# A change to a kernel

A Trainium2 kernel in raw Bass. Each change is traced through the code before it is run; then its result is given, and at the end why.

## The inputs

The reference program's inputs, by name, type and shape:

~~~text
L0_attn_x: float32 [8, 1024, 256]
L0_attn_conv1_w: float32 [1024, 1, 5]
L0_attn_conv1_b: float32 [1024]
L0_attn_conv2_w: float32 [256, 4, 5]
L0_attn_conv2_b: float32 [256]
L0_attn_ln0_g: float32 [256]
L0_attn_ln0_b: float32 [256]
L0_attn_Wq: float32 [4, 256, 256]
L0_attn_bq: float32 [4, 256]
L0_attn_Wk: float32 [4, 256, 256]
L0_attn_bk: float32 [4, 256]
L0_attn_Wv: float32 [4, 256, 256]
L0_attn_bv: float32 [4, 256]
L0_attn_lnA_g: float32 [4, 256]
L0_attn_lnA_b: float32 [4, 256]
L0_attn_W1: float32 [256, 1024]
L0_attn_b1: float32 [1024]
L0_attn_W2: float32 [1024, 256]
L0_attn_b2: float32 [256]
L0_attn_ln2_g: float32 [256]
L0_attn_ln2_b: float32 [256]
L0_ffn_fc1_A: float32 [64, 256, 64]
L0_ffn_fc1_B: float32 [64, 64, 1024]
L0_ffn_fc2_A: float32 [64, 1024, 64]
L0_ffn_fc2_B: float32 [64, 64, 256]
L0_ffn_fc1_logits: float32 [64]
L0_ffn_fc2_logits: float32 [64]
~~~

## The kernel

This version passes the check below. Parts that the changes do not touch are left out, as marked.

~~~python
import concourse.bass as bass
from concourse import mybir
from contextlib import ExitStack
F32 = mybir.dt.float32
F32R = mybir.dt.float32r
U32 = mybir.dt.uint32
I32 = mybir.dt.int32
ALU = mybir.AluOpType
ACT = mybir.ActivationFunctionType
P = 128
ENGINES = ("tensor", "vector", "scalar", "gpsimd", "sync")
class Stage:
    def __init__(self, nc, ctx, label):
        self.nc, self.ctx, self.label = nc, ctx, label
# ... lines 15 to 18 left out
    def do(self, engine, make, done=None, after=(), dma=None, apart=False):
        if done is not None:
            if engine not in self.sem:
                self.sem[engine] = self.ctx.enter_context(self.nc.semaphore(f"{self.label}_{engine}"))
# ... lines 23 to 26 left out
        if dma is not None:
            if dma not in self.dma_sem:
                tag = "_".join(str(x) for x in dma) if isinstance(dma, tuple) else dma
# ... lines 30 to 36 left out
        self.queue[engine].append((make, done, after, dma, apart))
# ... lines 38 to 50 left out
    def emit(self, engine, eng, iteration, where_is=None, ops=None):
        seen = {}
        for make, done, after, dma, apart in (self.queue[engine] if ops is None else ops):
            waited = False
            for item in after:
                if isinstance(item, At):
# ... lines 57 to 63 left out
                elif isinstance(item, Prev):
# ... lines 65 to 84 left out
class Prev:
    def __init__(self, name):
        self.name = name
class At:
    def __init__(self, stage, name, iteration):
        self.stage, self.name, self.iteration = stage, name, iteration
# ... lines 91 to 107 left out
def mm3(parts):
    def make(e):
        for out, (wh, wl), (xh, xl), start, stop in parts:
            e.matmul(out, wh, xh, start=start, stop=False)
            e.matmul(out, wh, xl, start=False, stop=False)
            last = e.matmul(out, wl, xh, start=False, stop=stop)
        return last
    return make
def conv_phase(nc, x, bands1, bands2, conv1_b, conv2_b, ln0, eye, h0, comp, tri, w_col, picks):
    B, N, H = x.shape
    S, W, TAPS_AHEAD = 4, 8, 2
    G = N // S
    MT = G // P
    CP = H // 32
    TILES = MT * S
    LANES = 2
    HB = 4
    xg = x.rearrange("b (g s) c -> b g s c", s=S)
    ctx = ExitStack()
    with ctx:
        sb = lambda n, s, d=F32: ctx.enter_context(nc.sbuf_tensor(n, s, d))
        pb = lambda n, s: ctx.enter_context(nc.psum_tensor(n, s, F32))
        band1 = sb("band1", [P, CP * HB * P])
        band1_hi = sb("band1_hi", [P, CP * HB, P], F32R)
        band1_lo = sb("band1_lo", [P, CP * HB, P], F32R)
        band2 = sb("band2", [P, CP * HB, 3, 32])
        bias1 = sb("bias1", [P, CP * HB])
        bias2 = sb("bias2", [P, CP])
# ... lines 136 to 139 left out
        xw = [sb(f"xw{l}", [P, MT, W, H]) for l in range(LANES)]
# ... lines 141 to 143 left out
        hidden = sb("hidden", [P, 2, HB, G + 2])
        convT = sb("convT", [P, 2, G])
# ... lines 146 to 155 left out
        setup = Stage(nc, ctx, "convset")
        work = Stage(nc, ctx, "conv")
        tail = Stage(nc, ctx, "convtail")
        PARTS = 4
        width = CP * HB * P // PARTS
        setup.do("scalar", lambda e: e.dma_start(identity[:, :], eye), dma="identity")
        setup.do("scalar", lambda e: e.dma_start(bias1[:, :], conv1_b), dma="bias1")
        half2 = CP * HB * 3 * 32 // 2
        flat2 = band2[:, :, :, :].rearrange("p b d n -> p (b d n)")
        for dst, src, n, k in ((band1, bands1, width, 0), (flat2, bands2, half2, 0), (band1, bands1, width, 1),
                               (flat2, bands2, half2, 1), (band1, bands1, width, 2), (band1, bands1, width, 3)):
            cols = slice(k * n, (k + 1) * n)
            setup.do("scalar", lambda e, d=dst, s=src, c=cols: e.dma_start(d[:, c], s[:, c]),
                     dma=("band1" if src is bands1 else "band2", k),
                     after=[At(work, ("x", 0), 0)] if (dst is flat2 or k) else [])
# ... lines 171 to 182 left out
        for l in range(LANES):
            setup.do("gpsimd", lambda e, l=l: e.memset(xw[l][:, 0, 0:2, :], 0.0), done=("pad0", l))
            setup.do("gpsimd", lambda e, l=l: e.memset(xw[l][:, MT - 1, W - 2:W, :], 0.0), done=("pad1", l))
        setup.do("gpsimd", lambda e: e.memset(hidden[:, :, :, 0:1], 0.0), done="pad2")
        setup.do("gpsimd", lambda e: e.memset(hidden[:, :, :, G + 1:G + 2], 0.0), done="pad3")
        def load(l, reg):
# ... lines 189 to 191 left out
            def copy(p0, p1, mt, w0, w1, s0, g0):
# ... lines 193 to 195 left out
                free = [Prev(("x_read", l)), Prev(("x_sent", l))]
                work.do(q, make, dma=("x", l), after=free + [At(setup, ("pad0", l), 0), At(setup, ("pad1", l), 0)])
# ... lines 198 to 211 left out
        steps = [(l, cp) for l in range(LANES) for cp in range(CP)]
        n_steps = len(steps)
        def earlier(kind, n, ring):
            return [(kind, n - ring)] if n >= ring else [Prev((kind, n - ring + n_steps))]
        def to_channels(n):
            l, cp = steps[n]
            bank = xt_ps[n % 2]
            for mt in range(MT):
                work.do("gpsimd", lambda e, mt=mt: e.tensor_copy(
                    xr[:, n % 2, :, mt, :].rearrange("p a (w c) -> p w a c", w=W),
                    xw[l][:, mt, :, 32 * cp:32 * cp + 32].rearrange("p w (a c) -> p w a c", a=2)),
                    done=("xr", n) if mt == MT - 1 else None,
                    after=[("x", l)] + earlier("xt", n, 2))
            for cg in range(2):
                for mt in range(MT):
                    last = cg == 1 and mt == MT - 1
                    work.do("tensor", lambda e, cg=cg, mt=mt: e.transpose(
                        bank[:, cg, mt * P:(mt + 1) * P], xr[:, n % 2, cg, mt, :], identity[:, :]),
                        done=("xt", n) if last else None,
                        after=[("xr", n), At(setup, "identity", 0)] + earlier("xt_lo", n, 2))
            r = n % 2
            flat = lambda t: t[:, :, :].rearrange("p a g -> p (a g)")
            hi = xt_hi[:, r, :, :].rearrange("p a g -> p (a g)")
            lo = xt_lo[:, r, :, :].rearrange("p a g -> p (a g)")
            work.do("scalar", lambda e: e.activation(hi, flat(bank), ACT.Copy), done=("xt_hi", n),
                    after=[("xt", n)] + earlier("conv1", n, 2))
            work.do("vector", lambda e: e.tensor_tensor(lo, flat(bank), hi.bitcast(F32), ALU.subtract),
                    done=("xt_lo", n), after=[("xt_hi", n)])
        def conv1(n):
            l, cp = steps[n]
            r = n % 2
            for cg in range(2):
                k = 2 * n + cg
                bank = hid_ps[k % 3]
                parts = [(bank[:, j, :], (band1_hi[:, 4 * cp + 2 * cg + j, :], band1_lo[:, 4 * cp + 2 * cg + j, :]),
                          (xt_hi[:, r, cg, :], xt_lo[:, r, cg, :]), True, True) for j in range(2)]
                free = [("hidden", k - 3)] if k >= 3 else [Prev(("hidden", k - 3 + 2 * n_steps))]
                work.do("tensor", mm3(parts), done=("hid", k),
                        after=[("xt_lo", n), At(setup, ("lo", cp * PARTS // CP), 0)] + free)
                if cg == 1:
                    work.event[("conv1", n)] = work.event[("hid", k)]
                for j in range(2):
                    blk = 2 * cg + j
                    work.do("scalar", lambda e, j=j, blk=blk, bank=bank: e.activation(
                        hidden[:, r, blk, 1:1 + G], bank[:, j, :], ACT.Gelu,
                        bias=bias1[:, 4 * cp + blk:4 * cp + blk + 1]),
                        done=("hidden", k) if j else None,
                        after=[("hid", k), At(setup, "bias1", 0)] + earlier("conv", n, 2))
        def conv2(n):
            l, cp = steps[n]
            r = n % 2
            for d in range(3):
                for blk in range(HB):
                    work.do("tensor", mm(conv_ps[32 * blk:32 * blk + 32, 0:G], band2[:, 4 * cp + blk, d, :],
                                         hidden[:, r, blk, d:d + G], d == 0, d == 2),
                            done=("conv", n) if d == 2 and blk == HB - 1 else None,
                            after=[("hidden", 2 * n + 1), At(setup, ("band2", 2 * cp // CP), 0), At(setup, "pad2", 0), At(setup, "pad3", 0)] + earlier("convT", n, 1))
            work.do("vector", lambda e: e.tensor_scalar(convT[:, r, :], conv_ps[:, 0:G], bias2[:, cp:cp + 1], None,
                                                        ALU.add),
                    done=("convT", n), after=[("conv", n), At(setup, "small", 0)] + earlier("back", n, 2))
        def to_tokens(n):
            l, cp = steps[n]
            r = n % 2
            bank = back_ps[r]
            for mt in range(MT):
                work.do("tensor", lambda e, mt=mt: e.transpose(bank[:, mt, :], convT[:, r, mt * P:(mt + 1) * P],
                                                               identity[:, :]),
                        done=("back", n) if mt == MT - 1 else None,
                        after=[("convT", n)] + earlier("y", n, 2))
            for mt in range(MT):
                ins = bank[:, mt, :].rearrange("p (j s c) -> p j s c", j=4, s=S)
                res = xw[l][:, mt, 2:2 + S, 32 * cp:32 * cp + 32].rearrange("p s (j c) -> p j s c", j=4)
                out = y[l][:, mt * S:(mt + 1) * S, 32 * cp:32 * cp + 32].rearrange("p s (j c) -> p j s c", j=4)
                work.do("vector", lambda e, i=ins, q=res, o=out: e.tensor_tensor(o, i, q, ALU.add),
                        done=("y", n) if mt == MT - 1 else None,
                        after=[("back", n), At(tail, ("ln", 1), "iteration before") if l else Prev(("ln", 0))])
            if cp == CP - 1:
                work.event[("x_read", l)] = work.event[("y", n)]
                work.event[("x_sent", l)] = work.event[("xr", n)]
        def finish(l):
            stage = (work, tail)[l]
            last = ("y", (l + 1) * CP - 1)
            return layernorm_pieces(
                stage, l, [y[l][:, t, :] for t in range(TILES)], [h[l][:, t, :] for t in range(TILES)],
                stats[:, l], moments[:, l], var_eps[:, l], rstd[:, l], minus_half, 1e-12, gain[:, :], shift[:, :],
                ready=[At(work, last, "same iteration") if l else last], free=[Prev(("h0", l))], done=("ln", l),
                first=[At(setup, "small", 0), At(setup, "half", 0)], step=TILES // 2)
# ... lines 299 to 310 left out
        for n in range(n_steps + 3):
# ... lines 312 to 319 left out
            if n - 3 >= CP and pieces:
                pieces.pop(0)()
            if 1 <= n <= 7:
                marks.append({e: len(work.queue[e]) for e in ENGINES})
# ... lines 324 to 326 left out
        for piece in pieces:
            before = {e: len(tail.queue[e]) for e in ENGINES if e != "sync"}
            piece()
            parts.append({e: tail.queue[e][before[e]:] for e in before})
        (store_0,), (store_1,) = work.queue["sync"], tail.queue["sync"]
        loads = []
        for l in range(LANES):
            work.queue["sync"] = []
            load(l, reg)
            loads.append(work.queue["sync"])
# ... lines 337 to 341 left out
        with nc.Block() as block:
            def body(name):
# ... lines 344 to 346 left out
                def steps(eng, i, first=False):
                    at = 0
                    for mark, part in zip(marks, parts):
                        put(eng, work, i, work.queue[name][at:mark[name]])
                        at = mark[name]
# ... lines 352 to 373 left out
                def program(eng):
# ... lines 375 to 383 left out
                        return
                    steps(eng, 0, first=True)
                    with eng.Fori(1, trips) as i:
                        steps(eng, i)
                    for part in parts:
                        put(eng, tail, trips - 1, part[name])
                return program
            for name in ENGINES:
                getattr_block(block, name)(body(name))
def attention_phase(nc, h_in, h_out, T, H, wqkv, rows, bq, bk, rope, tables):
    B = h_in.shape[0]
    L = wqkv.shape[0] - 1
    TILES = T // P
    DUOS = TILES // 2
    CB = H // P
    NH = 16
    HD = H // NH
    HB = P // HD
    LANES = 2
    TQ = 512
    QH = T // TQ
    BV, GAIN, SHIFT = range(3)
    ROWS = 3
    HT = TILES // QH
    ctx = ExitStack()
    with ctx:
# ... lines 410 to 426 left out
        ones = sb("onesB", [P, P])
# ... lines 428 to 431 left out
        hT_hi = sb("hT_hi", [P, CB, T], F32R)
        hT_lo = sb("hT_lo", [P, CB, T], F32R)
        gkT = sb("gkT", [P, CB, T])
        k_sums = sb("k_sums", [P, QH, CB])
# ... lines 436 to 443 left out
        G = sb("G", [P, CB, H + 1])
# ... lines 445 to 461 left out
        setup = Stage(nc, ctx, "attset")
        pair = Stage(nc, ctx, "attpair")
# ... lines 464 to 480 left out
        setup.do("gpsimd", lambda e: e.memset(ones[:, :], 1.0), done="ones")
        for s in range(LANES):
            setup.do("gpsimd", lambda e, s=s: e.memset(h[s][:, :, H:H + 1], 1.0), done=("ones", s))
        setup.do("vector", lambda e: e.tensor_tensor(w_lo[:, :, :], w_raw[:, :, :], w_hi[:, :, :].bitcast(F32),
                                                     ALU.subtract), done="w_lo", after=["w_hi"])
        first, consts = [At(setup, "first", 0)], [At(setup, "consts", 0)]
        k_tables = [At(setup, "cos_k", 0), At(setup, "sin_k", 0)]
        q_tables = [At(setup, "cos_q", 0), At(setup, "sin_q", 0)]
        w_now = [Prev("w_next"), At(setup, "w_lo", 0)]
        the_ones = [At(setup, "ones", 0)]
        def row(which, at=0, n=H):
            return lambda e: vec[:, bass.ds(reg[e][1] * (ROWS * H) + (which * H + at), n)]
        batch = lambda e, h, s: h[bass.ds(reg[e][0] * LANES + s, 1)].rearrange("a p (t c) -> (a p) t c", c=H)
        pair.do("sync", lambda e: e.dma_start(h_next[:, :, :], batch(e, h_in, 0)), dma="next",
                after=[Prev(("h", 0)), Prev(("hT", 0, QH - 1, CB - 1))])
        pair.do("sync", lambda e: e.dma_start(h[1][:, :, 0:H], batch(e, h_in, 1)), dma=("h", 1), after=[Prev(("sent", 1))])
        pair.do("gpsimd", lambda e: e.tensor_copy(h[0][:, :, 0:H], h_next[:, :, :]), done=("h", 0),
                after=["next", Prev(("sent", 0)), At(lay, ("hT", 0, QH - 1, CB - 1), "layer before")])
        def other(kind, s, *rest):
            return (kind, 0, *rest) if s else Prev((kind, 1, *rest))
        def split_h(s, half, stage=None, blocks=range(CB)):
            tok = slice(half * TQ, (half + 1) * TQ)
            stage = stage or lay
            for cb in blocks:
                if stage is pair:
                    b = half * CB + cb
                    bank, free = banks.tensors[b], LastUse(lay, banks, b, "layer before")
                    ready, used = ["next"], At(lay, ("q", 1, CB * QH - 1), "layer before")
                else:
                    bank, free = banks.take(("hT_lo", s, half, cb))
                    ready = [At(pair, ("h", s), "pair")] + [Prev(("ln", s, half)) if s else ("ln", s, half)]
                    used = ("q", 1 - s, CB * QH - 1)
                src = h_next if stage is pair else h[s]
# ... lines 514 to 519 left out
                stage.do("vector", lambda e, cb=cb, bank=bank: e.tensor_tensor(
                    hT_lo[:, cb, tok], bank[:, :], hT_hi[:, cb, tok].bitcast(F32), ALU.subtract),
                    done=("hT_lo", s, half, cb), after=[("hT_hi", s, half, cb)])
        def between(pieces, n=2):
            for _ in range(min(n, len(pieces))):
                pieces.pop(0)()
        def project(s, half, which, col, bias, dst, used, sums=None, small=()):
            tok = slice(half * TQ, (half + 1) * TQ)
            for db in range(CB):
                k = half * CB + db
                c = slice(col + db * P, col + (db + 1) * P)
                bank, free = banks.take(("g" + which, s, k))
                parts = [(bank[:, :], (w_hi[:, cb, c], w_lo[:, cb, c]), (hT_hi[:, cb, tok], hT_lo[:, cb, tok]),
                          cb == 0, cb == CB - 1) for cb in range(CB)]
                ready = [free, *w_now] + (
                    [("hT_lo", s, half, CB - 1)] if s else
                    [Prev(("hT_lo", s, half, CB - 1)), At(pair, ("hT_lo", s, QH - 1, CB - 1), "pair")])
                for cb in range(CB):
                    lay.do("tensor", mm3(parts[cb:cb + 1]), done=(which, s, k) if cb == CB - 1 else None, after=ready)
                    between(small, 5)
                def make(e, db=db, bank=bank):
                    kw = {} if sums is None else {"accum_out": sums[:, half, db:db + 1]}
                    return e.activation(dst[:, db, tok], bank[:, :], ACT.Gelu,
                                        bias=bias[:, bass.ds(reg[e][1] * CB + db, 1)], **kw)
                lay.do("scalar", make, done=("g" + which, s, k), after=[(which, s, k)] + used + first, apart=True)
        def keys(s, half, small=()):
            project(s, half, "k", H, bks, gkT, [other("kt", s, DUOS - 1), other("km", s)], k_sums, small)
        def queries(s, half):
            project(s, half, "q", 0, bqs, gT[s], [Prev(("out", s, DUOS - 1))])
        def rotate_q(s, half):
            tok = slice(half * TQ, (half + 1) * TQ)
            for db in range(CB):
                k = half * CB + db
                for nm, dst, tab in (("qc", qc[s], cos_q), ("qs", qs[s], sin_q)):
                    lay.do("vector", lambda e, dst=dst, tab=tab, db=db: e.scalar_tensor_tensor(
                        dst[:, db, tok], gT[s][:, db, tok], 0.21, tab[:, db, tok], ALU.add, ALU.mult),
                        done=(nm, s, k), after=[("gq", s, k), Prev(("out", s, DUOS - 1))] + q_tables)
# ... lines 557 to 578 left out
        def gram(s, u, small=()):
            r = u % 2
            for t in range(2):
                for db in range(CB):
                    lay.do("tensor", mm(g_ps[db][:, 0:H + 1], kr[:, r, t * H + db * P:t * H + (db + 1) * P],
                                        h[s][:, 2 * u + t, :], u == 0 and t == 0, u == DUOS - 1 and t == 1),
                           done=("G", s, u) if t == 1 and db == CB - 1 else None,
                           after=[("kr", s, u), At(setup, ("ones", s), 0), At(pair, ("h", s), "pair"),
                                  other("G_out", s), other("cst", s)])
                    between(small)
        def k_mean(s):
            lay.do("vector", lambda e: e.tensor_tensor(km_sum[:, :], k_sums[:, 0, :], k_sums[:, 1, :], ALU.add),
                   done=("km_sum", s), after=[("gk", s, CB * QH - 1)])
            lay.do("vector", lambda e: e.tensor_scalar(km[:, :], km_sum[:, :], 1.0 / T, 0.21, ALU.mult, ALU.add),
                   done=("km", s), after=[("km_sum", s)])
            for db in range(CB):
                lay.do("vector", lambda e, db=db: e.tensor_scalar(kmb[:, s, db, :], head_mask[:, :], km[:, db:db + 1], None,
                                                                  ALU.mult), done=("kmb", s) if db == CB - 1 else None,
                       after=[("km", s), Prev(("D", s))] + consts)
            lay.do("vector", lambda e: e.tensor_scalar(c21[:, :, :], kmb[:, s, :, :], 0.21, 1e-6 / P, ALU.mult, ALU.add),
                   done=("c21", s), after=[("kmb", s), other("cst_ps", s)])
        def denominators(s):
            bank = g_ps[0]
            ready = [("gq", s, CB * QH - 1), ("kmb", s), ("c21", s), ("G_out", s)]
            pieces = []
            for db in range(CB):
                pieces.append(lambda db=db: lay.do("tensor", mm(
                    bank[:, TILES * NH + db * HB:TILES * NH + (db + 1) * HB], ones[:, :], c21[:, db, :]),
                    done=("cst_ps", s) if db == CB - 1 else None, after=ready))
            for t in range(TILES):
                for db in range(CB):
                    pieces.append(lambda t=t, db=db: lay.do("tensor", mm(
# ... lines 611 to 620 left out
            pieces.append(invert)
# ... lines 622 to 635 left out
        def key_value(s):
            for db in range(CB):
                for cb in range(CB):
                    lay.do("tensor", mm(m_ps[:, db * P:(db + 1) * P], GT[:, cb, db * P:(db + 1) * P],
                                        wv[:, cb, db * P:(db + 1) * P], cb == 0, cb == CB - 1),
                           done=("kv_ps", s) if db == CB - 1 and cb == CB - 1 else None, after=[("GT", s), Prev("wv"), At(setup, "wv0", 0)])
# ... lines 642 to 646 left out
            lay.do("vector", lambda e: e.tensor_tensor(kv[:, s, :, :], kv_raw[:, :, :], mask, ALU.mult),
                   done=("kv", s), after=[("kv_raw", s), Prev(("out", s, DUOS - 1))])
        def turned_kv(s):
            lay.do("tensor", mm(m_ps[:, 0:CB * P], rot[:, :], kv[:, s, :, :].rearrange("p c n -> p (c n)")),
                   done=("rot_ps", s), after=[("kv", s)] + consts)
            lay.do("scalar", lambda e: e.activation(kv_rot[:, s, :, :].rearrange("p c n -> p (c n)"), m_ps[:, 0:CB * P],
                                                    ACT.Copy),
                   done=("kv_rot", s), after=[("rot_ps", s), Prev(("out", s, DUOS - 1))])
        def outputs(s, u, small=(), adder="gpsimd"):
            bank, free = banks.take(("att", s, u))
            for t in range(2):
                tok = slice((2 * u + t) * P, (2 * u + t + 1) * P)
                for db in range(CB):
                    o = bank[:, t * H + db * P:t * H + (db + 1) * P]
                    lay.do("tensor", mm(o, qc[s][:, db, tok], kv[:, s, db, :], True, False), after=[
                        ("qs", s, CB * QH - 1), ("kv", s), free])
# ... lines 663 to 672 left out
        def moments_of(s, half):
            sl = slice(HT * half, HT * (half + 1))
            for t in range(HT * half, HT * (half + 1)):
                lay.do("vector", lambda e, t=t: e.bn_stats(stats[:, t, :], y[:, t, :]), done=("stats", s, t),
                       after=[("y", s, t // 2)])
            for t in range(HT * half, HT * (half + 1)):
                lay.do("vector", lambda e, t=t: e.bn_aggr(moments[:, t, :], stats[:, t, :]), done=("mom", s, t),
                       after=[("stats", s, t)], apart=True)
            lay.do("vector", lambda e: e.tensor_scalar(var_eps[:, sl], moments[:, sl, 1], 1e-12, None, ALU.add),
                   done=("var", s, half), after=[("mom", s, HT * (half + 1) - 1)])
            lay.do("gpsimd", lambda e: e.tensor_tensor(rstd[:, sl], var_eps[:, sl], minus_half[:, 0:HT], ALU.pow),
                   done=("rstd", s, half), after=[("var", s, half), At(setup, "half", 0)])
        def normalise(s, half):
            sl = slice(HT * half, HT * (half + 1))
            lay.do("vector", lambda e: e.scalar_tensor_tensor(
                offset[:, sl], moments[:, sl, 0], -1.0, rstd[:, sl], ALU.mult, ALU.mult), done=("offset", s, half),
                after=[("rstd", s, half)])
            for t in range(HT * half, HT * (half + 1)):
                lay.do("scalar", lambda e, t=t: e.activation(y[:, t, :], y[:, t, :], ACT.Identity,
                                                             bias=offset[:, t:t + 1], scale=rstd[:, t:t + 1]),
                       done=("unit", s, t), after=[("offset", s, half)])
        def finish_on_vector(s, half):
            tiles = range(HT * half, HT * (half + 1))
            for t in tiles:
                lay.do("vector", lambda e, t=t: e.scalar_tensor_tensor(
                    y[:, t, :], y[:, t, :], moments[:, t, 0:1], row(GAIN)(e), ALU.subtract, ALU.mult),
                    done=("centred", s, t), after=[("mom", s, t)])
            for t in tiles:
                lay.do("vector", lambda e, t=t: e.scalar_tensor_tensor(
                    h[s][:, t, 0:H], y[:, t, :], rstd[:, t:t + 1], row(SHIFT)(e), ALU.mult, ALU.add),
                    done=("ln", s, half) if t == tiles[-1] else ("ln_part", s, t),
                    after=[("rstd", s, half), ("centred", s, t), ("G", s, DUOS - 1)])
        def affine(s, half):
            for u in range(2 * half, 2 * half + 2):
                yd = y[:, 2 * u:2 * u + 2, :]
                lay.do("vector", lambda e, yd=yd: e.tensor_tensor(yd, yd, two(row(GAIN)(e)), ALU.mult),
                       done=("gained", s, u), after=[("unit", s, 2 * u + 1)])
                lay.do("gpsimd", lambda e, yd=yd, u=u: e.tensor_tensor(h[s][:, 2 * u:2 * u + 2, 0:H], yd, two(row(SHIFT)(e)),
                                                                      ALU.add),
                       done=("ln", s, half) if u % 2 else ("ln_part", s, half), after=[("gained", s, u), ("G", s, DUOS - 1)])
        def fetch_weights():
            lay.do("sync", lambda e: e.dma_start(w_raw[:, :, :], next_w(e)[:, :, 0:2 * H]), dma="w_raw", after=w_now)
        def split_weights():
            lay.do("scalar", lambda e: e.activation(w_hi[:, :, :], w_raw[:, :, :], ACT.Copy), done="w_next_hi",
                   after=["w_raw", ("q", 1, CB * QH - 1)])
# ... lines 718 to 761 left out
        moments_of(0, 0)
        queries(1, 1)
        split_weights()
        normalise(0, 0)
# ... lines 766 to 771 left out
        affine(0, 0)
# ... lines 773 to 785 left out
        turned_kv(1)
        split_h(0, 0, blocks=range(1, CB))
        moments_of(0, 1)
        finish_on_vector(0, 1)
        outputs(1, 0)
        outputs(1, 1)
        outputs(1, 2, adder="vector")
        outputs(1, 3, adder="vector")
# ... lines 794 to 802 stand in the diff
            def store(e, s=s):
                return e.dma_start(batch(e, h_out, s), h[s][:, :, 0:H])
            pair.do("sync", store, dma=("sent", s), after=[
                At(lay, ("ln", s, half), "last layer") for half in range(QH)])
        with nc.Block() as block:
            def body(name):
                def emit_pair(eng, i, ops, layer=None):
                    where = {"pair": i, "last layer": i * L + (L - 1), "layer before": i * L - 1}
                    reg[eng] = (i, layer)
                    pair.emit(name, eng, i, where, ops)
                def layers(eng, i):
                    if lay.queue[name]:
                        with eng.Fori(0, L) as l:
                            reg[eng] = (i, l)
                            lay.emit(name, eng, i * L + l, {"pair": i})
                def transfers(eng):
                    fetch_next, load_1, *stores = pair.queue[name]
                    emit_pair(eng, 0, [fetch_next, load_1])
                    def pass_pair(i, last=False):
                        if not last:
                            emit_pair(eng, i + 1, [fetch_next])
                        layers(eng, i)
                        emit_pair(eng, i, stores)
                        if not last:
                            emit_pair(eng, i + 1, [load_1])
                    with eng.Fori(0, B // LANES - 1) as i:
                        pass_pair(i)
                    pass_pair(B // LANES - 1, last=True)
                    for s in range(LANES):
                        sem, per, const = pair.value(("sent", s), 0)
                        eng.wait_ge(sem, (B // LANES - 1) * per + const)
                def program(eng):
                    setup.credit(name, eng)
                    pair.credit(name, eng)
                    lay.credit(name, eng)
                    setup.emit(name, eng, 0)
                    if name == "sync":
                        transfers(eng)
                    else:
                        with eng.Fori(0, B // LANES) as i:
                            emit_pair(eng, i, pair.queue[name])
                            layers(eng, i)
                return program
            for name in ENGINES:
                getattr_block(block, name)(body(name))
def ffn_phase(nc, x, h_in, out, w1, b1, w2, rows2, comp, eye, w_col, picks):
    B, T, H = x.shape
    F = w1.shape[1] // (H // P)
    CB, FB = H // P, F // P
    LANES = 2
    TOK = T // LANES
    TILES = TOK // P
    GEL = 5
    B2, GAIN, SHIFT = range(3)
    ctx = ExitStack()
    with ctx:
        sb = lambda n, s, d=F32: ctx.enter_context(nc.sbuf_tensor(n, s, d))
        split = lambda n, s: (sb(n + "_hi", s, F32R), sb(n + "_lo", s, F32R))
        up = [split("up0", [P, CB, F]), split("up1", [P, CB, F])]
        down = [split("down0", [P, FB, H]), split("down1", [P, FB, H])]
# ... lines 863 to 869 left out
        setup = Stage(nc, ctx, "ffnset")
# ... lines 871 to 888 left out
        aT = [split(f"aT{s}", [P, CB, TOK]) for s in range(LANES)]
        act = [split(f"act{s}", [P, FB, TOK]) for s in range(LANES)]
# ... lines 891 to 896 left out
        ahead = Stage(nc, ctx, "ffnahead")
        work = Stage(nc, ctx, "ffn")
        reg = {}
        weights = [At(setup, ("w_lo", 1), 0)]
        consts = [At(setup, "consts", 0), At(setup, "half", 0)]
# ... lines 902 to 906 left out
        now = lambda name: At(ahead, name, "this batch")
        before = lambda name: At(work, name, "batch before")
        for s in range(LANES):
            ahead.do("sync", lambda e, s=s: e.dma_start(flat(hs[s]), pick(e, h_rows, s)), dma=("h", s),
                     after=[before(("y", 0, s, TILES // 2 - 1))])
        for s in range(LANES):
            ahead.do("sync", lambda e, s=s: e.dma_start(flat(xs[s]), pick(e, x_rows, s)), dma=("x", s),
                     after=[before(("sum", s))] + weights)
        turn_order = [(0, 0), (0, 1), (1, 0), (1, 1)]
        def transposes(k, s):
            src = (hs, x1)[k][s]
            stage = ahead if (k, s) == (0, 0) else work
            ready = [("h", 0)] if stage is ahead else [now(("h", s))] if k == 0 else [("ln1", s)]
            if stage is ahead:
                used = [before(("up", 1, 0, FB - 1))]
            else:
                used = [("up", 0, s, FB - 1)] if k else [Prev(("up", 1, s, FB - 1))]
            hi, lo = aT[s]
            for cb in range(CB):
                if stage is ahead:
# ... lines 927 to 946 left out
        def up_product(k, s):
# ... lines 948 to 950 left out
            def piece(fb):
# ... lines 952 to 961 left out
                used = [("down", 0, s, TILES // 2 - 1)] if k else [Prev(("down", 1, s, TILES // 2 - 1))]
# ... lines 963 to 968 left out
        def down_product(k, s):
            a_hi, a_lo = act[s]
            add = (hs, x1)[k][s]
            pair = [banks.take(("y", k, s, u)) for u in range(TILES // 2)]
            for bank, free in pair:
                work.do("tensor", lambda e, bank=bank: e.matmul(bank[:, :], zero[:, 0:P], zero[:, :], start=True, stop=False),
                        after=[free, At(setup, "zero", 0)])
            for fb in range(FB):
                for u, (bank, free) in enumerate(pair):
# ... lines 978 to 983 left out
            for u, (bank, free) in enumerate(pair):
                two = lambda t, u=u: t[:, 2 * u:2 * u + 2, :].rearrange("p t c -> p (t c)")
                ready = [("res", 0, s)] if k == 0 else [("ln1", s)]
                used = [("ln1", s)] if k else [Prev(("out_sent", s)), Prev(("ln3", s))]
# ... lines 988 to 990 left out
        def norms(k, s):
# ... lines 992 to 996 left out
            if k == 0:
                return [*layernorm_pieces(work, ("first", s), tiles(y), tiles(y), *st, 1e-12, vrow(GAIN), vrow(SHIFT),
                                          ready=[("y", 0, s, TILES // 2 - 1)], free=[], done=("ln0", s), first=consts),
                        plus_x,
                        *layernorm_pieces(work, ("second", s), tiles(y), tiles(x1), *st, 1e-5, None, None,
                                          ready=[("sum", s)], free=[Prev(("y", 1, s, TILES // 2 - 1))], done=("ln1", s))]
# ... lines 1003 to 1023 left out
        mark = {e: len(work.queue[e]) for e in ENGINES}
# ... lines 1025 to 1031 left out
        with nc.Block() as block:
            def body(name):
                def batch(eng, i, last=False):
                    reg[eng] = i
                    work.emit(name, eng, i, {"this batch": i}, work.queue[name][:mark[name]])
                    if not last:
                        reg[eng] = i + 1
                        ahead.emit(name, eng, i + 1, {"batch before": i})
                        reg[eng] = i
                    work.emit(name, eng, i, {"this batch": i}, work.queue[name][mark[name]:])
                def program(eng):
                    ahead.credit(name, eng)
                    work.credit(name, eng)
                    reg[eng] = 0
                    ahead.emit(name, eng, 0, {"batch before": -1})
                    with eng.Fori(0, B - 1) as i:
                        batch(eng, i)
                    batch(eng, B - 1, last=True)
                    if name == "sync":
                        for s in range(LANES):
                            sem, per, const = work.value(("out_sent", s), 0)
                            eng.wait_ge(sem, (B - 1) * per + const)
                return program
            for name in ENGINES:
                getattr_block(block, name)(body(name))
def rank_stage(nc, ctx, comp, tri, w_col, picks, rows_ps, picks_ps):
    logits = comp["logits"]
    N = logits.shape[1] // 2
    K = picks.shape[1] // 2
    R = P // 2
    sb = lambda n, s, d=F32: ctx.enter_context(nc.sbuf_tensor(n, s, d))
    row = sb("logit_row", [N, 2, N])
    col = sb("logit_col", [N, 2])
    before = sb("before", [N, N])
# ... lines 1066 to 1083 left out
    pre.do("gpsimd", lambda e: e.memset(onesN[:, :], 1.0), done="ones")
# ... lines 1085 to 1097 left out
    for f in range(2):
        V(lambda e, f=f: e.tensor_scalar(weight[:, f, :], onesN[:, :], expo[:, f:f + 1], None, ALU.mult), ("weight", f), ["kept", "ones"])
# ... lines 1100 to 1110 left out
        for half in range(2):
# ... lines 1112 to 1116 left out
def compose_phase(nc, up, down, comp, identity, eye, w_col, picks, setup):
    bases = (("A1", "B1"), ("A2", "B2"))
    N, _, R = comp["A1"].shape
    K = picks.shape[1] // 2
    ctx = ExitStack()
    with ctx:
# ... lines 1123 to 1135 left out
        stages = []
        for f in range(2):
# ... lines 1138 to 1141 left out
            WA = min(512, d_in)
            A_BANKS = d_in // WA
            small_a = d_in < d_out
            slots = (Stage(nc, ctx, f"comp_ahead{f}"), Stage(nc, ctx, f"comp{f}"))
# ... lines 1146 to 1151 left out
            def load_pair(f, q, stage, a_rows, B_d, MB, d_out):
                for half in range(2):
# ... lines 1154 to 1156 left out
                    stage.do("sync", load_a, dma=("A", q), after=[Prev(("AT_ps", q))])
                for half in range(2):
# ... lines 1159 to 1162 left out
                    stage.do("sync", load_b, dma=("B", q), after=[Prev(("B_lo", q))])
# ... lines 1164 to 1173 left out
            def prepare(f, q, stage, MB, WA, A_BANKS, d_out, small_a, work):
                weight = lambda e: w_col[:, f, bass.ds(reg[e] * 2 + q, 1)]
                multiplied = Prev(("mm", 1)) if q else At(work, ("mm", 0), "before")
                for m in range(MB):
                    at = m * P
                    stage.do("tensor", lambda e, m=m, at=at: e.transpose(
                        t_ps[2 * q + at // 512][:, at % 512:at % 512 + P], A[:, q, m, :, :].rearrange("p h r -> p (h r)"),
                        identity[:, :]), done=("AT_ps", q) if m == MB - 1 else None,
                        after=[("A", q), Prev(("AT_lo", q, A_BANKS - 1))])
                for i in range(A_BANKS):
# ... lines 1184 to 1189 left out
            def multiply(q, MB, NW, A_BANKS, d_out, slots):
                parts = []
                for m in range(MB):
                    for n in range(d_out // NW):
                        at = m * d_out + n * NW
                        parts.append((acc[at // 512][:, at % 512:at % 512 + NW],
                                      tuple(t[:, q, m * P:(m + 1) * P] for t in AT),
                                      tuple(t[:, q, n * NW:(n + 1) * NW] for t in Bs), False, False))
                event = lambda name: name if q else At(slots[0], name, "this")
                slots[1].do("tensor", mm3(parts), done=("mm", q),
                            after=[event(("AT_lo", q, A_BANKS - 1)), event(("B_lo", q))])
            for q in range(2):
                load_pair(f, q, slots[q], a_rows, B_d, MB, d_out)
            prepare(f, 0, slots[0], MB, WA, A_BANKS, d_out, small_a, slots[1])
            prepare(f, 1, slots[1], MB, WA, A_BANKS, d_out, small_a, slots[1])
            multiply(0, MB, NW, A_BANKS, d_out, slots)
            mark = {e: len(slots[1].queue[e]) for e in ENGINES}
            multiply(1, MB, NW, A_BANKS, d_out, slots)
            stages.append((slots, mark, A_BANKS))
        post = [Stage(nc, ctx, f"compout{f}") for f in range(2)]
        for f, (hi, lo) in enumerate((up, down)):
            for i in range(4):
                cols = slice(i * 512, (i + 1) * 512)
                fl = lambda t: t[:, :, :].rearrange("p a b -> p (a b)")[:, cols]
                last = At(stages[f][0][1], ("mm", 1), K // 4 - 1)
                post[f].do("tensor", lambda e, i=i: e.matmul(acc[i][:, :], zero[:, 0:P], zero[:, :], start=False, stop=True),
# ... lines 1216 to 1219 left out
                           done=("lo", i), after=[("hi", i)])
        def wait_for(eng, stage, name, iteration=0):
            sem, per, const = stage.value(name, iteration)
            eng.wait_ge(sem, iteration * per + const)
        with nc.Block() as block:
            def body(name):
                def group(eng, f, i, last=False):
                    (ahead, work), mark, _ = stages[f]
                    emit = lambda ops: (number.clear(), work.emit(name, eng, i, {"this": i}, ops))
                    reg[eng] = i
                    emit(work.queue[name][:mark[name]])
                    if not last:
                        reg[eng] = i + 1
                        number.clear()
                        ahead.emit(name, eng, i + 1, {"before": i})
                        reg[eng] = i
                    emit(work.queue[name][mark[name]:])
                def program(eng):
                    for stage in (start, setup):
                        stage.credit(name, eng)
                    start.emit(name, eng, 0)
                    for f in range(2):
                        (ahead, work), mark, _ = stages[f]
                        ahead.credit(name, eng)
                        work.credit(name, eng)
                        post[f].credit(name, eng)
                        if name == "tensor":
                            if f == 0:
                                wait_for(eng, start, "zero")
                                wait_for(eng, start, "identity")
                            else:
                                wait_for(eng, post[0], ("lo", 3))
                            for i in range(4):
                                eng.matmul(acc[i][:, :], zero[:, 0:P], zero[:, :], start=True, stop=False)
                        if name == "scalar" and f == 1:
                            wait_for(eng, stages[0][0][1], ("mm", 1), K // 4 - 1)
                        if name == "sync" and f == 1:
                            for q, stage in enumerate(stages[0][0]):
                                wait_for(eng, stage, ("AT_ps", q), K // 4 - 1)
                                wait_for(eng, stage, ("B_lo", q), K // 4 - 1)
                        reg[eng] = 0
                        number.clear()
                        ahead.emit(name, eng, 0, {"before": -1})
                        is_load = lambda op: op[3] is not None
                        setup.emit(name, eng, 0, ops=[op for op in setup.queue[name] if is_load(op) == (f == 0)])
                        with eng.Fori(0, K // 4 - 1) as i:
                            group(eng, f, i)
                        group(eng, f, K // 4 - 1, last=True)
                        post[f].emit(name, eng, 0)
                return program
            for name in ENGINES:
                getattr_block(block, name)(body(name))
def layernorm_pieces(stage, key, ins, outs, stats, moments, var_eps, rstd, minus_half, eps, gain, shift,
                     ready, free, done, first=(), step=None):
    n = len(ins)
    step = step or n
    def measure(a, b):
        for t in range(a, b):
            stage.do("vector", lambda e, t=t: e.bn_stats(stats[:, t, :], ins[t]), done=("stats", key, t),
# ... lines 1279 to 1296 left out
    def apply(a, b):
        for t in range(a, b):
# ... lines 1299 to 1302 left out
                    outs[t], ins[t], rstd[:, t:t + 1], shift, ALU.mult, ALU.add), done=event,
                    after=[("centred", key, t)] + ready)
            else:
                stage.do("vector", lambda e, t=t: e.tensor_scalar(
                    outs[t], ins[t], moments[:, t, 0:1], rstd[:, t:t + 1], ALU.subtract, ALU.mult), done=event,
                    after=ready)
    steps = (measure, centre, apply) if gain is not None else (measure, apply)
    return [lambda f=f, a=a: f(a, min(a + step, n)) for f in steps for a in range(0, n, step)]
def fixed(operand, e):
    return operand(e) if callable(operand) else operand
def getattr_block(block, name):
    return {"tensor": block.tensor, "vector": block.vector, "scalar": block.scalar,
            "gpsimd": block.gpsimd, "sync": block.sync}[name]
def build(nc, t):
    comp = {n: t[n] for n in ("logits", "logit_col", "index", "A1", "B1", "A2", "B2")}
    K = comp["index"].shape[1] - 1
    with nc.sbuf_tensor("w_col", [P, 2, K // 2], F32) as w_col, nc.sbuf_tensor("picks", [1, 2 * K], I32) as picks:
        conv_phase(nc, t["x"], t["bands1"], t["bands2"], t["bias1"], t["bias2"], t["ln0"], t["eye"], t["h0"],
                   comp, t["tri"], w_col, picks)
# ... lines 1322 to 1324 left out
def layout(inputs):
# ... lines 1326 to 1355 left out
    L, T = w.shape[0], x.shape[1]
# ... lines 1357 to 1408 left out
~~~

## The check

Each version is built for the chip and then run in the instruction-level simulator with its race detector on. The run must end, and the outputs must be finite and agree with the reference within bounds. A version can fail by a data race, a semaphore race, a deadlock, NaN or inf, wrong values, a read of memory that it has not written, or a refusal by the build. The simulator fills memory that was never written with NaN and refuses most reads of bytes that still belong to an earlier tile. The race detector takes semaphore waits and drains, with what follows from them, as order. Queue order serves between TensorE's matmuls and transposes, except in the row-tile case below; on another engine it does not order a compute instruction's write after an earlier compute instruction's read, whatever the distance. It also counts as data races, when nothing orders them, two engines on one PSUM bank and 32-partition quadrant, reads included; two matmuls from different row tiles of one tiling mode into one bank and quadrant; and two Pool instructions in which different Q7 cores both read or both write the same 16 partitions, the cores being counted from each operand's start partition. A wait on an engine's compute instruction covers its earlier compute instructions. Most reads of SBUF or PSUM bytes last written under another tensor's name are refused, padding included.

## Change 1, to the kernel above

~~~diff
--- before.py
+++ after.py
@@ -794,9 +794,8 @@
         split_h(0, 1)
         moments_of(1, 0)
         moments_of(1, 1)
-        normalise(1, 0)
+        finish_on_vector(1, 0)
         finish_on_vector(1, 1)
-        affine(1, 0)
         for half in range(QH):
             split_h(0, half, pair)
         for s in range(LANES):
~~~

### Trace

1. Hunk 1, first line: `normalise(1, 0)` becomes `finish_on_vector(1, 0)`. This drops the vector write of `offset[:, 0:4]` and four scalar in-place writes of `y[:, 0..3, :]`. It adds eight vector instructions on `y`, `moments`, `rstd`, `vec` and `h[1][:, 0..3, 0:H]`. Hunk 1, second removal: `affine(1, 0)` goes, and with it two vector multiplies on `y` and two gpsimd adds into `h[1]`. Event `("ln", 1, 0)` moves from the gpsimd semaphore to the vector semaphore. No tensor is allocated, and no PSUM is touched.

2. Indices. `HT = TILES // QH`. The `affine` loop covers duos 0 and 1 for half 0, so it covers tiles 0..3 if HT is 4, matching `tiles = range(0, HT)`. With T=1024, TILES=8, QH=2, HT=4. New events are `("centred",1,0..3)`, `("ln_part",1,0..2)` and `("ln",1,0)` at t=3. The neighbouring call for half 1 makes `ln_part` 4..6 and centred 4..7. Does any name collide? The old `("ln_part",1,0)` came only from the removed affine, so none does.

3. Are waits on removed names left behind? Printed users of `offset`, `unit` and `gained` sit inside `normalise` and `affine` themselves. Half 1 of each lane already creates no such event. The wait lists of the adders (lines 663 to 672) are left out and cannot be inspected. Printed waits on `("ln",1,0)` are `Prev(("ln", s, half))` in `split_h` and `At(lay, ("ln", s, half), "last layer")` for the store. Both go by name and would follow the new engine, as they do for half 1.

4. Read after write inside the new block. `centred(1,t)` waits `("mom",1,t)`, a vector event that covers the earlier bn_stats reads of `y` and follows the write of `moments`. `ln(1,t)` waits `("centred",1,t)` and `("rstd",1,0)`, so `y` and `rstd` are both complete. The Trainium skill's Vector page warns that DRAIN does not protect same-engine reads. Here explicit semaphore waits stand for each one.

5. Writes to `h[1]` tiles 0..3: do any readers remain? Gram matmuls are covered by `("G", 1, DUOS - 1)`, and the lane 1 transposes precede them on the tensor queue. The residual adders must have finished `("y",1,t//2)` before stats, hence before mom. The last-layer store waits for both `ln` halves. The next load of `h[1]` waits `Prev(("sent", 1))`.

6. Next layer's readers of `h[1]`: the tensor transposes wait `Prev(("ln",1,0))`, now a vector count at the last tile, which also covers the three `ln_part` instructions. Gram follows those on the tensor queue. An adder reading `h[1]` comes after attention matmuls, so it inherits the order.

7. Overwrite of `y` in the next layer: lane 0 adders write `y[:, 0:2, :]`, which vector `ln(1,0..1)` read. Could a gpsimd adder run early? The output matmuls wait `("kv", 0)`, a vector instruction of the next layer issued after this whole block. A wait on it covers the earlier vector reads, and the adder consumes the matmul result. That closes it even without the unseen wait list.

8. Overwrites of `moments` and `rstd`. The next `bn_aggr(0,t)` waits `("stats",0,t)`, a vector instruction later than the centred reads. The gpsimd `rstd(0,0)` waits `("var",0,0)`, again later than vector `ln(1,*)`. In this layer gpsimd `rstd(1,0)` overwrites what scalar `unit(0,t)` read. Vector `gained(0,u)` waited on those units before `var(1,0)`, so that is ordered.

9. `offset` is no longer rewritten by lane 1. Next layer's `offset(0,0)` overwrites what scalar `unit(0,t)` read, and vector already waited for `("unit",0,2u+1)` in `affine(0, 0)`. The order survives without the removed block.

10. Did the removed waits order something else on scalar or gpsimd? The gpsimd copy into `h[0]` carries its own `sent`, `next` and `hT` waits. Printed scalar writes of `gkT`, `gT` and `kv_rot` name their readers too, those of `gT` only indirectly, through `out`. Left-out gpsimd work could have leaned on the removed waits, but no printed line shows it.

11. Deadlock check. On vector, the new `ln` blocks on gpsimd `rstd(1,0)`, which needs `var(1,0)`, queued earlier on vector. Gpsimd `rstd(1,1)` needs `var(1,1)`, also earlier, because both `moments_of` calls precede. `G(1,last)` precedes `outputs(1, *)` on tensor. No cycle forms.

12. Legality and values. The instruction form is already used for half 1, all operands are SBUF from partition 0, and pointer scalars are [P,1] fp32. `row(GAIN)(e)` takes vector's own `reg`. ((y−mean)·gain)·rstd+shift equals the old expression apart from rounding.

13. Weighing: no fault was found. The riskiest new access is the vector read of `y` in `ln(1,t)` against the next layer's adder. The `("kv", s)` wait in `outputs` closes it. The remaining doubt lies in left-out wait lists. The forecast is a pass.

Verdict before the run: it passes the check (chance of passing: 90 in 100).

### Result

The version failed with a data race.

~~~text
RaceCondition: Single-core race (core 0)
WRITE(hT_hi) without proper synchronization with prior op READ(hT_hi) which is DVE instruction #1100, but this WRITE is only synchronized with DVE instructions through #1098.
Prior Instruction I-4037 : DVE TensorTensor wait:S[att_scalar]>=R[DVE_tmp_4034] out=[dt.float32r@hT_lo_set+512:[[2048, 128], [1, 512]]] in=[dt.float32@bank3_set:[[512, 128], [1, 512]], dt.float32@hT_hi_set+512:[[2048, 128], [1, 512]]] op=AluOpType.subtract  update:S[att_vector]++1
Current Instruction I-4207 : ACT Activation wait:S[attpair_tensor]>=R[Activation_tmp_4204] out=[dt.float32r@hT_hi_set+512:[[2048, 128], [1, 512]]] in=[dt.float32@bank2_set:[[512, 128], [1, 512]], 0, 1, 0] func=ActivationFunctionType.Copy  update:S[attpair_scalar]++1
~~~

## Trying a fix

The prior read, DVE #1100, subtracts `hT_hi` at offset 512 with `bank3` into `hT_lo` on the `att` semaphores: block 0 of `split_h(0, 1)` in the last layer. The current ACT write is the `attpair` split of the next pair: `b = half * CB + cb` is 2, hence `bank2` and the same offset. Its `used` names only `("q", 1, CB * QH - 1)`, a product that precedes this read. No projection consumes that last split, so none orders it. The scalar units of `normalise(1, 0)` waited for vector `offset`, queued after the read; replacing that line removed the order, leaving #1098. Step 10 missed this. The pair split must wait for the layer's `("hT_lo", 0, half, CB - 1)`. Putting it in `ready` likely holds the transposes, for which the ACT write waits, without restoring lane 1's old path.

~~~diff
--- before.py
+++ after.py
@@ -506,5 +506,6 @@
                     b = half * CB + cb
                     bank, free = banks.tensors[b], LastUse(lay, banks, b, "layer before")
-                    ready, used = ["next"], At(lay, ("q", 1, CB * QH - 1), "layer before")
+                    ready = ["next", At(lay, ("hT_lo", 0, half, CB - 1), "layer before")]
+                    used = At(lay, ("q", 1, CB * QH - 1), "layer before")
                 else:
                     bank, free = banks.take(("hT_lo", s, half, cb))
~~~

Each half's pair transposes should now follow the last layer's vector subtraction of that half, and the ACT write follows its transpose, so #1100 is covered. The vector event is queued before the new lane 1 block and needs nothing from the next pair, so no cycle is seen. The first pair relies on the vector semaphore's credit, which `Prev` already uses. What remains is how left-out lines use `ready`, and another pair-boundary order that the removed scalar or gpsimd waits carried. Chance of passing: 85 in 100.

The patched version passed the check.

The run confirms that waiting for the layer's subtract orders the pair copies; no chip run was made. The patch cures the fault and keeps the whole change. It holds the pair's transposes as well, although only the scalar write needs the wait, and so gives up some of their freedom to run ahead. Placing the event in `ready` was a guess at left-out lines, which the pass bears out.

## Why change 1 failed

The check's rule decides: a wait on an engine's compute instruction covers its earlier compute instructions. `("unit", 1, t)` waited on `("offset", 1, 0)`, queued on vector after the subtracts, so order existed without a named dependency.

A chip would likely keep correct outputs (not run). The disturbed subtract feeds `hT_lo` values that the pair's own subtract, later on the FIFO vector queue, replaces before lane 0's `project` reads them.

The trace in hindsight. Step 10 is where the fault was passed over. It asked whether the removed waits ordered something else on scalar, then answered with "Printed scalar writes of `gkT`, `gT` and `kv_rot` name their readers too". That list omits `hT_hi`, the other operand of the subtract printed in `split_h`, used by both the layer and the pair stage. Reading `ready` and `used` in the pair branch would have shown that neither names a `hT_lo` event.

Step 9 followed the removed `offset` event only to `offset` itself, never to the vector instructions queued before it. Step 13 then ranked `y` as the riskiest access, although the risk lay in a buffer that the change does not touch.

To carry over. When a change moves work off an engine, list every wait that engine loses and every earlier instruction those waits covered. Then check the later reads and writes of that engine, and of engines that wait on it, across the loop boundary too, against the conflicting accesses of those instructions. Each such pair must still be ordered, by a wait in its own `after` list, through other waits or drains that remain, or, between TensorE's matmuls and transposes, by queue order (the row-tile case apart).
